# A change to a kernel

A Trainium2 kernel in raw Bass. Each change is traced through the code before it is run; then its result is given, and at the end why.

## The inputs

From the reference program:

~~~python
kernel_name = 'mk_metaformer_d2_conv_nchw128_13fca7'
~~~

The reference program's inputs, by name, type and shape:

~~~text
x: float32 [4, 128, 64, 64]
L0_conv_w_reduce: float32 [32, 128]
L0_conv_b_reduce: float32 [32]
L0_conv_w_span: float32 [392, 32]
L0_conv_b_span: float32 [392]
L0_ffn_sigma: float32 [16]
L0_ffn_phi: float32 [4096, 16]
L0_ffn_M_u: float32 [4, 3, 128, 128]
L0_ffn_M_phi_plus: float32 [4, 16, 128, 128]
L0_ffn_M_phi_minus: float32 [4, 16, 128, 128]
L0_ffn_log_weights: float32 [4]
L0_ffn_gumbel: float32 [4]
L1_conv_W_sp: float32 [16, 9]
L1_conv_b_sp: float32 [9]
L1_conv_W_o1: float32 [128, 8]
L1_conv_b_o1: float32 [8]
L1_conv_W_o2: float32 [8, 128]
L1_conv_b_o2: float32 [128]
L1_conv_W_i1: float32 [128, 8]
L1_conv_b_i1: float32 [8]
L1_conv_W_i2: float32 [8, 128]
L1_conv_b_i2: float32 [128]
L1_ffn_router_w: float32 [128, 8]
L1_ffn_router_b: float32 [8]
L1_ffn_expert_w: float32 [8, 128, 128]
L1_ffn_expert_b: float32 [8, 128]
~~~

## The kernel

This version passes the check below. Parts that the changes do not touch are left out, as marked.

~~~python
from contextlib import ExitStack
import numpy as np
import concourse.bass as bass
from concourse import mybir
F32 = mybir.dt.float32
BF16 = mybir.dt.bfloat16
ALU = mybir.AluOpType
ACT = mybir.ActivationFunctionType
AX = mybir.AxisListType
NB, C, H, W = 4, 128, 64, 64
T = H * W
P = 128
CH = 512
NCH = T // CH
NT = CH // P
# ... lines 16 to 18 left out
WP = W + 2 * PADW
RT = T // P
SLOTS = RT + KW - 1
NE = 8
# ... lines 23 to 29 stand in the diff
        self.nc, self.tag, self.ctx = nc, tag, ExitStack()
    def __enter__(self):
        return self
    def __exit__(self, *a):
        return self.ctx.__exit__(*a)
    def sb(self, name, shape, dt=F32):
        return self.ctx.enter_context(self.nc.sbuf_tensor(f"{self.tag}_{name}", shape, dt))
    def ps(self, name, shape, dt=F32):
        return self.ctx.enter_context(self.nc.psum_tensor(f"{self.tag}_{name}", shape, dt))
    def sem(self, name):
        return self.ctx.enter_context(self.nc.semaphore(f"{self.tag}_{name}"))
def split3(eng, src, tmp, hi, mid, lo, step):
    step(eng.tensor_copy(hi, src))
    step(eng.tensor_tensor(tmp, src, hi, ALU.subtract))
    step(eng.tensor_copy(mid, tmp))
    step(eng.tensor_tensor(lo, tmp, mid, ALU.subtract))
def prepare(nc, I, S):
    with Arena(nc, "prep") as A:
# ... lines 48 to 51 left out
        sg = A.sb("sg", [P, 3, KF])
# ... lines 53 to 58 left out
        mp = A.sb("mp", [P, 2, 2, KF * C])
        mu = A.sb("mu", [P, 2, 3, C])
        acc = A.sb("acc", [P, 2, KF * C])
        au = A.sb("au", [P, 3, C])
        ab = A.sb("ab", [P, KX * C])
        tmp = A.sb("tmp", [P, KX * C])
        parts = A.sb("parts", [P, 3, KX * C], BF16)
# ... lines 66 to 68 left out
        pw = A.ps("pw", [P, 512])
        pb = A.ps("pb", [1, 512])
        small_in = A.sem("small_in")
        mats_in = [A.sem(f"mats_in{k}") for k in range(2)]
# ... lines 73 to 79 left out
        parts_out = A.sem("parts_out")
# ... lines 81 to 84 left out
        def _(sp):
            sp.dma_start(lg[:, 0, :], I["lw"].partition_broadcast(P)).then_inc(small_in, 16)
            sp.dma_start(lg[:, 1, :], I["gum"].partition_broadcast(P)).then_inc(small_in, 16)
            sp.dma_start(sg[:, 0, :], I["sigma"].partition_broadcast(P)).then_inc(small_in, 16)
            sp.dma_start(wr[:], I["w_reduce"]).then_inc(small_in, 16)
            sp.dma_start(br[:], I["b_reduce"]).then_inc(small_in, 16)
            sp.dma_start(ws[:], I["w_span"]).then_inc(small_in, 16)
            sp.dma_start(bs[:], I["b_span"]).then_inc(small_in, 16)
            sp.dma_start(prio[:], I["prio"]).then_inc(small_in, 16)
            sp.dma_start(d2[:], I["d2"].rearrange("p (a b) -> p a b", a=16)).then_inc(small_in, 16)
# ... lines 95 to 105 stand in the diff
                for side in (0, WP - PADW):
                    sp.dma_start(S["XN"][b][:, side:side + PADW, :], zero[0:H, 0:PADW * C].rearrange(
                        "h (w c) -> h w c", c=C)).then_inc(out_done, 16)
                    n += 1
# ... lines 110 to 112 left out
            sp.dma_start(S["SP"][32], zero[:, 0:2 * KX]).then_inc(out_done, 16)
            sp.dma_start(S["VP"], zero[0:66, 0:NB * 66].rearrange("h (b w) -> h b w", b=NB)).then_inc(out_done, 16)
            sp.wait_ge(wc_ready, 3)
            sp.dma_start(S["WC"], wc[:]).then_inc(out_done, 16)
            sp.dma_start(S["KB"], kb[:]).then_inc(out_done, 16)
            sp.dma_start(S["D2M"], d2[:].rearrange("p a b -> p (a b)")).then_inc(out_done, 16)
            n += 5
# ... lines 120 to 127 stand in the diff
        def _(pe):
            pe.wait_ge(small_in, 16 * 9)
            pe.matmul(pw[:, 0:TAPS * NG], wr[:], ws[:], start=True, stop=True).then_inc(wprod, 1)
            pe.matmul(pb[:, 0:TAPS * NG], br[:], ws[:], start=True, stop=True).then_inc(wprod, 1)
# ... lines 132 to 139 left out
        def _(v):
# ... lines 141 to 149 left out
            v.tensor_tensor(kb[:], pb[:, 0:TAPS * NG], bs[:], ALU.add).then_inc(wc_ready, 1)
            step(v.tensor_tensor(sm[:, 2, :], lg[:, 0, :], lg[:, 1, :], ALU.add))
# ... lines 152 to 154 left out
            step(v.tensor_reduce(s1[:, 1:2], sm[:, 1, :], AX.X, ALU.add))
# ... lines 156 to 163 left out
            step(v.tensor_tensor(sm[:, 8, :], sm[:, 7, :], sm[:, 3, :], ALU.add))
            step(v.memset(mk[:], 0.0))
            for i in range(4):
                step(v.tensor_scalar(mk[:, 0:16 >> i], mk[:, 0:16 >> i], sm[:, 6, i:i + 1], None, ALU.add))
            v.tensor_tensor(d2[:], d2[:], mk[:].rearrange("p (a o) -> p a o", o=1).to_broadcast([P, 16, 4]),
                            ALU.mult).then_inc(wc_ready, 1)
            for i in range(4):
                v.wait_ge(mats_in[i % 2], 48 * (i // 2 + 1))
                wi = sm[:, 8, i:i + 1]
                for dst, src in ((acc, mp[:, i % 2]), (au, mu[:, i % 2])):
                    if i == 0:
                        last = v.tensor_scalar(dst[:], src, wi, None, ALU.mult)
                    else:
                        last = v.scalar_tensor_tensor(dst[:], src, wi, dst[:], ALU.mult, ALU.add)
# ... lines 178 to 180 left out
            for x, (op, m) in enumerate(((ALU.add, 0), (ALU.subtract, 1))):
# ... lines 182 to 186 left out
                if x:
                    v.wait_ge(parts_out, 48)
                split3(v, ab[:], tmp[:], parts[:, 0, :], parts[:, 1, :], parts[:, 2, :], step)
                v.sem_inc(parts_ready, 1)
def normalise_in(nc, I, S):
    NQ, D = NB * NCH, 4
    with Arena(nc, "lnc") as A:
# ... lines 194 to 260 left out
        def _(act):
# ... lines 262 to 267 left out
            with act.Fori(0, NQ // D) as i:
                for k in range(D):
                    act.wait_ge(x_turned, D * i + k + 1 + D)
                    act.wait_ge(outs[k], 64 * i + 64)
                    act.activation(xt[:, k], px[:, k].rearrange("p (t c) -> p t c", t=NT), ACT.Copy).then_inc(xt_ready, 1)
# ... lines 273 to 282 left out
                for k in range(D):
                    act.wait_ge(xn_turned, D * i + k + 1)
                    act.activation(xnc[:, k], pn[:, k], ACT.Copy).then_inc(xnc_ready, 1)
# ... lines 286 to 310 left out
SR = 4
HT = 25
def involution(nc, I, S):
# ... lines 314 to 323 left out
    with Arena(nc, "inv") as A:
# ... lines 325 to 348 left out
        def _(sp):
# ... lines 350 to 352 left out
            with sp.Fori(0, NQ // 4) as i:
                for c in range(4):
# ... lines 355 to 357 left out
                    for j in range(KW):
                        for r in range(2):
                            dst = X7[64 * r:64 * r + 64, j, bass.ds((i % 2) * (16 * C) + (3 + 4 * c) * C, CH)]
# ... lines 361 to 367 left out
        def _(pool):
# ... lines 369 to 373 left out
            with pool.Fori(0, NQ // 4) as i:
                for c in range(4):
                    q = 4 * i + c
                    for p, k in enumerate(pairs):
# ... lines 378 to 381 left out
                        pool.tensor_tensor(psm[:, p % SR, :], prod[:, slot(c, t0), :], prod[:, slot(c, t1), :],
                                           ALU.add).then_inc(pair_done, 1)
        @block.tensor
        def _(pe):
# ... lines 386 to 396 left out
            with pe.Fori(0, NQ // 4) as i:
                for c in range(4):
# ... lines 399 to 404 left out
                    for k, tt in enumerate(items):
# ... lines 406 to 409 left out
                        if len(tt) == 1:
                            pe.wait_ge(mul_done, M0 + TAPS * q + tt[0] + 1)
                            src = prod[:, slot(c, tt[0]), :]
                        else:
                            p = pairs.index(k)
                            pe.wait_ge(pair_done, NPAIR * q + NPAIR + p + 1)
                            src = psm[:, p % SR, :]
# ... lines 417 to 419 left out
        def _(act):
# ... lines 421 to 431 left out
            def load_xt(q, k):
                src = S["XT"].rearrange(tiles, p=P, t=NT)
                src = src[q] if isinstance(q, int) else src[bass.ds(q, 1)].rearrange("o p t c -> (o p) t c")
# ... lines 435 to 439 left out
            with act.Fori(0, NQ // 4) as i:
                for c in range(4):
# ... lines 442 to 447 left out
                    act.activation(cv[:, k], acc[:, k], ACT.Copy).then_inc(cv_ready, 1)
# ... lines 449 to 485 left out
def forward(nc, I, S):
    NU = NB * 2
    with Arena(nc, "fwd") as A:
# ... lines 489 to 495 left out
        so = A.sb("so", [P, 2, 2, HH, 2 * C])
# ... lines 497 to 502 left out
        pt = A.ps("pt", [P, 4, CH])
# ... lines 504 to 508 left out
        u_ready, turned, x1c_ready = A.sem("u_ready"), A.sem("turned"), A.sem("x1c_ready")
# ... lines 510 to 519 left out
        def _(sp):
            sp.dma_start(ident[:], I["ident"]).then_inc(const_in, 16)
            sp.dma_start(d1[:], I["d1"]).then_inc(const_in, 16)
            sp.dma_start(ph[:], I["phix"].rearrange("(q h p) k -> q h (p k)", q=P, h=16)).then_inc(const_in, 16)
            with sp.Fori(0, NU // 2) as i:
                for k in range(2):
                    sp.wait_ge(turned, 4 * (2 * i + k) + 4)
                    sp.sem_inc(passed, 1)
                    sp.wait_ge(u_ready, 2 * i + k + 1)
# ... lines 529 to 538 left out
        def _(v):
# ... lines 540 to 553 left out
            def body(n, k, more, i):
                if more:
                    v.wait_ge(u_ready, n + 2)
# ... lines 557 to 564 left out
            for n in range(2):
                v.wait_ge(f_done, 8 * NU + 2 * n + 2)
                v.tensor_copy(po[:, 1, 8 * n:8 * n + 8, :].rearrange("p h m -> p (h m)"),
                              pf[:, 2 * n + 1, 0:16 * KX]).then_inc(so_ready, 1)
        @block.scalar
        def _(act):
            act.sem_inc(turned, 8)
            act.sem_inc(x1c_ready, 4)
            act.sem_inc(u_ready, 2)
# ... lines 574 to 580 left out
            def normalise(n, k):
# ... lines 582 to 587 left out
                m.then_inc(u_ready, 1)
            def body(n, k, more, i):
                if k == 0:
                    act.wait_ge(c_out, 16 * i + 16)
                for c in range(4):
                    act.wait_ge(turned, 4 * n + c + 9)
                    dst = x1c[:, 0, :].rearrange("c (q m) -> c m q", q=P)[:, 16 * k + 4 * c:16 * k + 4 * c + 4]
                    act.activation(dst, pt[:, c, :].rearrange("c (m q) -> c m q", m=4),
                                   ACT.Copy).then_inc(x1c_ready, 1)
# ... lines 597 to 599 left out
                for c in range(4):
                    act.wait_ge(f_done, 8 * n + 2 * c + 1)
                    act.activation(so[:, 0, k, 2 * c:2 * c + 2, :].rearrange("p h m -> p (h m)"),
                                   pf[:, 2 * (c % 2), :], ACT.Copy).then_inc(so_a, 1)
                for half, ready in ((0, so_a), (1, so_ready)):
                    act.wait_ge(ready, 4 * n + 6)
                    dst = S["SF"][:, 16 * half:16 * half + 16].rearrange("b f (l y h) m -> b y (f l) (h m)", y=2, l=8)
                    dst = dst[i, k] if isinstance(i, int) else dst[bass.ds(i, 1), k].rearrange("o q m -> (o q) m")
                    act.dma_start(dst, so[:, half, k].rearrange("p h m -> p (h m)")).then_inc(
                        s_out[half][k], 16)
                if k == 1:
                    act.wait_ge(x1c_ready, 4 * n + 8)
                    dst = S["X1C"][i] if isinstance(i, int) else S["X1C"][bass.ds(i, 1)].rearrange("o c t -> (o c) t")
                    act.dma_start(dst, x1c[:, 0, :]).then_inc(c_out, 16)
            normalise(0, 0)
            units(act, body)
            for n in range(2):
                act.wait_ge(f_done, 8 * NU + 2 * n + 1)
                act.activation(po[:, 0, 8 * n:8 * n + 8, :].rearrange("p h m -> p (h m)"),
                               pf[:, 2 * n, 0:16 * KX], ACT.Copy).then_inc(so_a, 1)
# ... lines 620 to 629 left out
        def _(pe):
# ... lines 631 to 639 left out
            def body(n, k, more, i):
                pe.wait_ge(u_ready, n + 3)
# ... lines 642 to 657 left out
def filters(nc, I, S):
    with Arena(nc, "flt") as A:
        sp_ = A.sb("sp", [P, 2, 2, 2 * KX])
# ... lines 661 to 663 left out
        parts = A.sb("parts", [KX, 2, 3, 2, 2 * NF2], BF16)
        pv = A.ps("pv", [KX, 2, 2, 256])
        loads = [A.sem(f"loads{k}") for k in range(2)]
# ... lines 667 to 671 left out
        def _(sp):
            for f in range(NF1):
# ... lines 674 to 676 left out
                sp.dma_start(sp_[:, k, 0], spx[f]).then_inc(loads[k], 16)
                sp.dma_start(sp_[:, k, 1], spx[16 + f]).then_inc(loads[k], 16)
                sp.dma_start(fw[:, k], I["fw"][f].rearrange("b (p s f) -> b p s f", p=2, s=4)[:, :, 0:2]).then_inc(loads[k], 16)
        @block.tensor
        def _(pe):
            for f in range(NF1):
                k = f % 2
                pe.wait_ge(loads[k], 48 * (f // 2) + 48)
                if f >= 2:
                    pe.wait_ge(chain, 4 * (f - 1))
                for x in range(2):
                    for part in range(2):
                        m = pe.matmul(pv[:, k, x], sp_[:, k, part, x * KX:x * KX + KX],
                                      fw[:, k, part].rearrange("b s f -> b (s f)"), start=part == 0, stop=part == 1)
                m.then_inc(v_done, 1)
        @block.vector
        def _(v):
# ... lines 694 to 698 left out
            for f in range(NF1):
# ... lines 700 to 703 left out
                split3(v, pv[:, k], tmp[:], parts[:, k, 0], parts[:, k, 1], parts[:, k, 2], step)
                v.sem_inc(parts_ready, 1)
        @block.scalar
        def _(act):
            for f in range(NF1):
                k = f % 2
                act.wait_ge(parts_ready, f + 1)
                for s in range(3):
                    act.dma_start(S["VS"][s, f].rearrange("k x c f -> k x (c f)"), parts[:, k, s]).then_inc(outs[k], 16)
            for k in range(2):
                act.wait_ge(outs[k], 48 * ((NF1 + 1 - k) // 2))
V_PARTS, A_PARTS = (0, 0, 1, 0, 1, 2), (0, 1, 0, 2, 1, 0)
# ... lines 716 to 731 stand in the diff
        in_v = [A.sem(f"in_v{k}") for k in range(2)]
        in_s = [A.sem(f"in_s{k}") for k in range(2)]
# ... lines 734 to 740 stand in the diff
                return ap[i]
            n = len(ap.shape)
            names = [f"x{k}" for k in range(n)]
            return ap[bass.ds(i, 1)].rearrange(f"{' '.join(names)} -> ({names[0]} {names[1]}) {' '.join(names[2:])}")
        @block.gpsimd
        def _(sp):
# ... lines 747 to 753 stand in the diff
                                 one(S["VS"][part], f).rearrange("k x c f -> k (x c f)")).then_inc(in_v[k], 16)
                sp.dma_start(F[:, k].rearrange("b p s f -> b (p s f)"), one(I["fw"], f)).then_inc(in_s[k], 16)
                for part in range(2):
                    src = S["SF"].rearrange("n f b m -> f b n m")
                    sp.dma_start(Ss[:, k, part], one(src, f + 16 * part)).then_inc(in_s[k], 16)
            load(0, 0)
            load(1, 1)
# ... lines 761 to 768 stand in the diff
                sp.wait_ge(in_s[k], 48 * (NF1 // 2 + 1))
        @block.tensor
        def _(pe):
            def second_step(f, k, unit):
# ... lines 773 to 901 stand in the diff
        F = A.sb("f", [P, 2, 3, P])
        to = A.sb("to", [P, 2, 2, 2 * CH])
        pt = A.ps("pt", [P, 2, 2, 2 * CH])
        loads = [A.sem(f"loads{k}") for k in range(2)]
# ... lines 906 to 908 left out
        def f_loop(eng, body):
            with eng.Fori(0, NF1 // 2) as i:
                for k in range(2):
                    body(2 * i + k, k, i)
            body(NF1 - 1, 0, NF1 // 2)
        def at(ap, f):
            return ap[f] if isinstance(f, int) else ap[bass.ds(f, 1)].rearrange("o p m -> (o p) m")
        @block.gpsimd
        def _(pool):
            def body(f, k, i):
                pool.wait_ge(t_done, 2 * f + 2)
                pool.dma_start(Y[:, k].rearrange("p x c m -> p (x c m)"),
                               at(S["YD"].rearrange("f p r e -> f p (r e)"), f)).then_inc(loads[k], 16)
                pool.dma_start(F[:, k].rearrange("p s b -> p (s b)"), at(I["fi"], f)).then_inc(loads[k], 16)
            f_loop(pool, body)
        @block.tensor
        def _(pe):
            pe.sem_inc(t_done, 4)
            def body(f, k, i):
                pe.wait_ge(loads[k], 32 * i + 32)
                for c, free in ((0, tr), (1, ti)):
                    pe.wait_ge(free, f + 1)
                    for x in range(2):
                        for part, w in enumerate(((0, 2), (1, 0))[c]):
                            m = pe.matmul(pt[:, k, c, CH * x:CH * x + CH], F[:, k, w, :], Y[:, k, x, part, :],
                                          start=part == 0, stop=part == 1)
                    m.then_inc(t_done, 1)
            f_loop(pe, body)
        @block.scalar
        def _(act):
            act.sem_inc(tr, 2)
# ... lines 940 to 942 left out
            def body(f, k, i):
                act.wait_ge(t_out[k], 32 * i + 32)
                act.wait_ge(t_done, 2 * f + 5)
                act.activation(to[:, k, 0, :], pt[:, k, 0, :], ACT.Copy).then_inc(tr, 1)
            f_loop(act, body)
        @block.vector
        def _(v):
            def body(f, k, i):
                v.wait_ge(t_out[k], 32 * i + 32)
                v.wait_ge(t_done, 2 * f + 6)
                v.tensor_copy(to[:, k, 1, :], pt[:, k, 1, :]).then_inc(ti, 1)
            f_loop(v, body)
        @block.sync
        def _(sp):
            def body(f, k, i):
                for c, ready in ((0, tr), (1, ti)):
                    sp.wait_ge(ready, f + 3)
                    sp.dma_start(at(S["TD"], f + 16 * c), to[:, k, c, :]).then_inc(t_out[k], 16)
            f_loop(sp, body)
            for k in range(2):
                sp.wait_ge(t_out[k], 32 * (NF1 // 2 + 1 - k) + 32)
def tokens_back(nc, I, S, X):
    HB = 32
    D = 4
    with Arena(nc, "bck") as A:
        d2 = A.sb("d2", [P, 64])
        Tt = A.sb("t", [P, D, 2 * NB * C])
        px = A.ps("px", [P, 2, 8, 64])
        const_in = A.sem("const_in")
        loads = [A.sem(f"loads{k}") for k in range(D)]
# ... lines 973 to 980 left out
        def _(pool):
            src = S["TD"][0:32].rearrange("f (l h) m -> h (f l) m", l=4)
            with pool.Fori(0, HB // D) as i:
                for k in range(D):
                    pool.wait_ge(x_done, D * i + k + 1)
                    pool.dma_start(Tt[:, k], src[bass.ds(D * i + k, 1)].rearrange("o q m -> (o q) m")).then_inc(loads[k], 16)
        @block.tensor
        def _(pe):
            pe.sem_inc(x_done, D)
            pe.wait_ge(const_in, 32)
            with pe.Fori(0, HB // D) as i:
                for k in range(D):
                    pe.wait_ge(loads[k], 16 * i + 16)
# ... lines 994 to 998 left out
        def _(v):
            v.sem_inc(x_added, 2)
            v.wait_ge(const_in, 32)
            with v.Fori(0, HB // D) as i:
                for k in range(D):
# ... lines 1004 to 1006 left out
                    v.tensor_tensor(xs, px[:, k % 2].rearrange("c (x b) q -> c x b q", x=2), xs, ALU.add).then_inc(x_added, 1)
def ln_tensor(pe, onesm, src, pm, pvar, sq, s, n, credit=0, depth=2):
    for j in range(depth):
        pe.wait_ge(s["src"], depth * n + j + 1 + credit)
        pe.wait_ge(s["d"], depth * n + j + 1)
        pe.matmul(pm[:, j], onesm[:], src(j), start=True, stop=True).then_inc(s["mean"], 1)
# ... lines 1013 to 1016 left out
def ln_vector(v, src, pm, d, sd, out, s, n, depth=2):
    for j in range(depth):
        v.wait_ge(s["mean"], depth * n + j + 1)
        v.wait_ge(s["out"], depth * n + j + 1)
        v.tensor_tensor(d[:, j], src(j), pm[:, j], ALU.subtract).then_inc(s["d"], 1)
# ... lines 1022 to 1024 left out
def ln_scalar(act, d, sq, sd, pvar, eps, s, n, depth=2):
# ... lines 1026 to 1033 left out
    for j in range(depth):
        act.wait_ge(s["sd"], depth * n + j + 1 + depth)
        act.activation(sd[:, j], sd[:, j], ACT.Exp, scale=-0.5).then_inc(s["rs"], 1)
def ln_sems(A, tag):
    return {k: A.sem(f"{tag}_{k}") for k in ("src", "mean", "d", "sq", "var", "sd", "rs", "out")}
def second_norm(nc, I, X, XN, pool4):
    NQ, D = NB * NCH, 4
    with Arena(nc, "ln2") as A:
# ... lines 1042 to 1054 left out
        def _(pool):
            pool.memset(onesm[:], 1.0 / C).then_inc(set_up, 1)
            pool.memset(eps[:], EPS_C).then_inc(set_up, 1)
            pool.sem_inc(s["src"], NQ)
# ... lines 1059 to 1078 left out
def gates(nc, I, XN, pool4, cosp, ci):
    with Arena(nc, "gat") as A:
# ... lines 1081 to 1090 left out
        ps = A.ps("ps", [P, 512])
# ... lines 1092 to 1096 left out
        def _(sp):
            for dst, name in ((wsp, "W_sp"), (bsp, "b_sp"), (wo1, "W_o1"), (bo1, "b_o1"), (wo2, "W_o2"),
                              (wi1, "W_i1"), (bi1, "b_i1"), (wi2, "W_i2"), (bi2, "b_i2")):
                sp.dma_start(dst[:], I[name]).then_inc(w_in, 16)
# ... lines 1101 to 1127 left out
        def _(pe):
# ... lines 1129 to 1133 left out
            pe.matmul(ps[0:8, 16:16 + NB], wi1[:], gap[:], start=True, stop=True).then_inc(pe_done, 1)
# ... lines 1135 to 1140 left out
def image(nc, S, XN, ci):
    with Arena(nc, "img") as A:
# ... lines 1143 to 1155 left out
        def _(act):
            for q in range(NB * NCH):
# ... lines 1158 to 1160 left out
                act.activation(vr[:, q % 4], pv[:, q % 4], ACT.Copy).then_inc(vr_ready, 1)
# ... lines 1162 to 1170 left out
def experts(nc, I, S, X, cosp, out):
    GR = 2048
    NGR, GC, GT = NB * T // GR, GR // CH, GR // P
    NCHAIN = 20
    NM = NE - 2
    with Arena(nc, "moe") as A:
# ... lines 1177 to 1203 left out
        def _(sp):
            for dst, src in ((ident[:], I["ident"]), (ew[:], I["expert_w"]), (rw[:], I["router_w"]),
                             (rb[:], I["router_b"].partition_broadcast(P)), (prio[:], I["prio8"])):
                sp.dma_start(dst, src).then_inc(const_in, 16)
# ... lines 1208 to 1210 left out
            dst = out.rearrange("b c (h n m) -> b h n c m", h=2, n=GC)
# ... lines 1212 to 1219 left out
        def _(pool):
# ... lines 1221 to 1225 left out
            pool.sem_inc(s["src"], 1)
# ... lines 1227 to 1231 left out
            with pool.Fori(0, NGR) as i:
                pool.wait_ge(conv_done, GC * i + GC)
                for ti in range(3):
                    src = rows[bass.ds(i // 2, 1), bass.ds((i % 2) * 32 + ti, 32), :]
                    for tj in range(3):
                        pool.dma_start(v9[3 * ti + tj:3 * ti + tj + 1], src[:, :, tj:tj + W]).then_inc(v9_in, 16)
        @block.tensor
        def _(pe):
# ... lines 1240 to 1251 left out
            with pe.Fori(0, NGR) as i:
# ... lines 1253 to 1256 left out
                for h in range(GC // 2):
                    for j in range(2):
                        n = 2 * h + j
                        pe.wait_ge(s["src"], GC * i + n + 1)
# ... lines 1261 to 1283 left out
        def _(act):
# ... lines 1285 to 1287 left out
            with act.Fori(0, NGR) as i:
                act.wait_ge(conv_done, GC * i + GC)
                act.activation(cs[:], cosp[:, bass.ds(i // 2, 1), :].rearrange("p o c -> p (o c)"), ACT.Copy).then_inc(cs_ready, 1)
# ... lines 1291 to 1295 left out
                for t in range(GT):
                    act.wait_ge(lg_done, (GT + 1) * i + t + 2)
                    act.wait_ge(yt_used, GT * i + max(t, 2))
                    for k in range(2):
                        act.activation(yt[:, t % 3, k], ex[:, 2 * (t % 3) + k, 0:C], ACT.Identity,
                                       scale=gb[:, 7, t, 4 * k:4 * k + 1]).then_inc(begun, 1)
                    if t == 0:
                        act.wait_ge(gt_turned, i + 1)
                        act.activation(gt[:], pl[:, P:2 * P], ACT.Copy).then_inc(gt_ready, 1)
        @block.vector
        def _(v):
# ... lines 1307 to 1339 left out
            def finish_chunk(i, n):
                v.wait_ge(yt_used, GT * i + 4 * n + 4 + 2)
                v.wait_ge(outs[n % 2], 16 * (GC // 2 * i + n // 2) + 16)
                v.tensor_tensor(fin[:, n % 2], x3[:, n], pf[:], ALU.add).then_inc(fin_ready, 1)
            with v.Fori(0, NGR) as i:
                for h in range(GC // 2):
                    for n in (2 * h, 2 * h + 1):
                        v.wait_ge(conv_done, GC * i + n + 1 + GC)
                        v.tensor_tensor(x3[:, n], X[:, bass.ds(i * GR + n * CH, CH)], pf[:], ALU.add).then_inc(s["src"], 1)
                    v.wait_ge(s["src"], GC * i + 2 * h + 3)
                    ln_vector(v, lambda j: x3[:, 2 * h + j], pm, d, sd, lambda j: z[:, 2 * h + j], s, (GC // 2) * i + h)
                gate(i)
                for t in range(GT):
                    v.wait_ge(lg_done, (GT + 1) * i + t + 2)
                    for m in range(NM):
                        k, e = m % 2, m // 2 + 1
                        src, ge = ex[:, 2 * (t % 3) + k, C * e:C * e + C], gb[:, 7, t, 4 * k + e:4 * k + e + 1]
# ... lines 1357 to 1360 left out
                        v.scalar_tensor_tensor(yt[:, t % 3, k], src, ge, yt[:, t % 3, k],
                                               ALU.mult, ALU.add).then_inc(mixed, 1)
# ... lines 1363 to 1378 left out
def tables():
    a, bl = np.arange(NA), np.arange(8)
    d1 = np.zeros((NA, 8, 2, 16, 8))
    th = 2 * np.pi * np.outer(a, np.arange(17)) / 32
    for k in bl:
        d1[:, k, 0, :, k] = np.cos(th[:, 0:16])
        d1[:, k, 1, 0, k] = np.cos(th[:, 16])
        d1[:, k, 1, 1:, k] = -np.sin(th[:, 1:16])
    b, f2 = np.arange(P), np.arange(NF2)
    fw = np.zeros((NF1, P, 2, 4, NF2))
    fi = np.zeros((NF1, NF2, 3, P))
    for f1 in range(NF1):
        f = f1 + 32 * f2
        for z in range(2):
            t = 2 * np.pi * (np.outer(b + z, f) % 4096) / 4096
            c, s = np.cos(t), np.sin(t)
            fw[f1, :, 0, 2 * z:2 * z + 2] = np.stack([c, -s], 1)
            if f1 not in (0, 16):
                fw[f1, :, 1, 2 * z:2 * z + 2] = np.stack([s, c], 1)
        t = 2 * np.pi * (np.outer(f, b) % 4096) / 4096
        w = (1.0 if f1 in (0, 16) else 2.0) / 4096
        fi[f1] = np.stack([np.cos(t), np.sin(t), -np.sin(t)], 1) * w
    d2 = np.zeros((32, 4, NA, 4))
    for k in range(4):
        d2[0:17, k, :, k] = np.cos(2 * np.pi * np.outer(np.arange(17), a) / 32)
        d2[17:, k, :, k] = -np.sin(2 * np.pi * np.outer(np.arange(1, 16), a) / 32)
    return {
        "ident": np.eye(P), "d1": d1.reshape(P, 2 * P), "fw": fw.reshape(NF1, P, 8 * NF2),
        "fi": fi.reshape(NF1, NF2, 3 * P), "d2": d2.reshape(P, 64),
        "prio": np.tile(np.array([4.0, 3.0, 2.0, 1.0]), (P, 1)),
        "prio8": np.tile(np.arange(8.0, 0.0, -1.0), (P, 1)),
    }
def delta():
    d = np.zeros((T, 2), np.float32)
    d[0:2, 0] = 1.0
    d[2, 1] = 1.0
    return d
def layout(a):
    g = np.ascontiguousarray
    r = {
# ... lines 1419 to 1426 stand in the diff
        "b_i2": a["L1_conv_b_i2"].reshape(-1, 1), "router_w": a["L1_ffn_router_w"], "router_b": a["L1_ffn_router_b"],
        "expert_w": a["L1_ffn_expert_w"].transpose(1, 0, 2).reshape(C, NE * C), "expert_b": a["L1_ffn_expert_b"],
    }
    return {k: g(v) for k, v in r.items()}
def build(nc, I, out, stages):
    def dram(name, shape, dt=F32):
        return nc.dram_tensor(name, shape, dt).ap()
    S = {
        "XN": dram("s_xn", [NB, H, WP, C]), "XT": dram("s_xt", [NB * T, C]),
        "XNC": dram("s_xnc", [NB * NCH, C, CH]), "X1": dram("s_x1", [NB * T, C]),
        "X1C": dram("s_x1c", [NB, C, T]), "SF": dram("s_sf", [NB, 33, P, 2 * C]), "SP": dram("s_sp", [33, P, 2 * KX]),
        "WC": dram("s_wc", [P, TAPS * NG]), "KB": dram("s_kb", [1, TAPS * NG]), "D2M": dram("s_d2m", [P, 64]),
        "AS": dram("s_as", [2, 3, KX, C, C], BF16), "VP": dram("s_vp", [66, NB, 66]),
        "VS": dram("s_vs", [3, NF1, KX, 2, 2, NF2], BF16),
        "YD": dram("s_yd", [NF1, NF2, 16, C]), "TD": dram("s_td", [33, P, 2 * NB * C]),
    }
    for f in stages:
        f(nc, I, S, out) if f is layer_one else f(nc, I, S)
def kernel(**inputs):
    import concourse.bacc as bacc
    from concourse.bass_utils import run_bass_kernel_spmd
    nc = bacc.Bacc("TRN2", target_bir_lowering=False, num_devices=1)
    arrays, I = {}, {}
    for name, a in layout({k: np.asarray(v) for k, v in inputs.items()}).items():
        arrays[f"in_{name}"] = a
        I[name] = nc.dram_tensor(f"in_{name}", a.shape, mybir.dt.from_np(a.dtype), kind="ExternalInput").ap()
    for name, a in tables().items():
        a = a.astype(np.float32)
        arrays[f"table_{name}"] = a
        I[name] = nc.dram_tensor(f"table_{name}", a.shape, F32, kind="ExternalInput").ap()
# ... lines 1457 to 1460 left out
~~~

## The check

Each version is built for the chip and then run in the instruction-level simulator with its race detector on. The run must end, and the outputs must be finite and agree with the reference within bounds. A version can fail by a data race, a semaphore race, a deadlock, NaN or inf, wrong values, a read of memory that it has not written, or a refusal by the build. The simulator fills memory that was never written with NaN and refuses most reads of bytes that still belong to an earlier tile.

## Change 1, to the kernel above

~~~diff
--- before.py
+++ after.py
@@ -23,7 +23,7 @@
 KF = 16
 KX = KF + 2
 NF1, NF2, NA = 17, 128, 16
-FT = 32
+FT = 64
 EPS_C, EPS_T = 1e-6, 1e-5
 class Arena:
     def __init__(self, nc, tag):
@@ -95,11 +95,11 @@
             for i in range(4):
                 if i > 1:
                     sp.wait_ge(mats_used, i - 1)
-                sp.dma_start(mp[:, i % 2, 0, :].rearrange("d (k e) -> d k e", k=KF),
-                             I["Mpp"][i].rearrange("k d e -> d k e")).then_inc(mats_in[i % 2], 16)
-                sp.dma_start(mp[:, i % 2, 1, :].rearrange("d (k e) -> d k e", k=KF),
-                             I["Mpm"][i].rearrange("k d e -> d k e")).then_inc(mats_in[i % 2], 16)
-                sp.dma_start(mu[:, i % 2], I["Mu"][i].rearrange("k d e -> d k e")).then_inc(mats_in[i % 2], 16)
+                sp.dma_start(mp[:, i % 2, 0, :].rearrange("e (k d) -> e k d", k=KF),
+                             I["Mpp"][i].rearrange("k e d -> e k d")).then_inc(mats_in[i % 2], 16)
+                sp.dma_start(mp[:, i % 2, 1, :].rearrange("e (k d) -> e k d", k=KF),
+                             I["Mpm"][i].rearrange("k e d -> e k d")).then_inc(mats_in[i % 2], 16)
+                sp.dma_start(mu[:, i % 2], I["Mu"][i].rearrange("k e d -> e k d")).then_inc(mats_in[i % 2], 16)
             sp.wait_ge(zero_ready, 1)
             n = 0
             for b in range(NB):
@@ -120,8 +120,8 @@
             for x in range(2):
                 sp.wait_ge(parts_ready, x + 1)
                 for s in range(3):
-                    sp.dma_start(S["AS"][x, s].rearrange("k d e -> d k e"), parts[:, s, :].rearrange(
-                        "d (k e) -> d k e", k=KX)).then_inc(parts_out, 16)
+                    sp.dma_start(S["AS"][x, s].rearrange("k e d -> e k d"), parts[:, s, :].rearrange(
+                        "e (k d) -> e k d", k=KX)).then_inc(parts_out, 16)
             sp.wait_ge(parts_out, 96)
             sp.wait_ge(out_done, 16 * n)
         @block.tensor
@@ -716,16 +716,18 @@
 KROWS = KX * len(V_PARTS)
 def spectrum(nc, I, S):
     NTL = NF2 // FT
-    UF = 12 * NB
+    NUN = 2 * NTL
+    NPR = C // 8
+    UB = 3 * NB
     with Arena(nc, "spc") as A:
         AS = A.sb("as", [KROWS, 2, C, C], BF16)
         V = A.sb("v", [KROWS, 2, 2, 2, NF2], BF16)
-        G = A.sb("g", [P, FT, 4, C])
-        U = A.sb("u", [P, 2, NF2 * UF + 32])
+        G = A.sb("g", [P, C, 2, FT])
+        U = A.sb("u", [P, 2, 3, 3, NB, NF2])
         Ss = A.sb("s", [P, 2, 2, NB, 2 * C])
         F = A.sb("f", [P, 2, 2, 4, NF2])
-        yo = A.sb("yo", [P, 8, C])
-        pg = A.ps("pg", [P, 4, 512])
+        yo = A.sb("yo", [P, 2, FT // 4, C])
+        pg = A.ps("pg", [P, 2, 2, 512])
         pu = A.ps("pu", [P, 2, 512])
         py = A.ps("py", [P, 2, 4, C])
         as_in = A.sem("as_in")
@@ -734,7 +736,7 @@
         u_done, u_ready = A.sem("u_done"), A.sem("u_ready")
         g_done, ga, gd = A.sem("g_done"), A.sem("ga"), A.sem("gd")
         y_done, ya, yd = A.sem("y_done"), A.sem("ya"), A.sem("yd")
-        y_out, pad_ready = A.sem("y_out"), A.sem("pad_ready")
+        y_out = [A.sem(f"y_out{k}") for k in range(2)]
         block = A.ctx.enter_context(nc.Block())
         def one(ap, i):
             if isinstance(i, int):
@@ -747,7 +749,7 @@
             for g, part in enumerate(A_PARTS):
                 for x in range(2):
                     sp.dma_start(AS[KX * g:KX * g + KX, x].rearrange("k e d -> k (e d)"),
-                                 S["AS"][x, part].rearrange("k d e -> k (d e)")).then_inc(as_in, 16)
+                                 S["AS"][x, part].rearrange("k e d -> k (e d)")).then_inc(as_in, 16)
             def load(f, k):
                 for g, part in enumerate(V_PARTS):
                     sp.dma_start(V[KX * g:KX * g + KX, k].rearrange("k x c f -> k (x c f)"),
@@ -761,8 +763,8 @@
             with sp.Fori(0, NF1 // 2) as i:
                 for k in range(2):
                     f = 2 * i + k
-                    sp.wait_ge(u_done, 3 * NB * (f + 1))
-                    sp.wait_ge(g_done, 32 * NTL * (f + 1))
+                    sp.wait_ge(u_done, UB * (f + 1))
+                    sp.wait_ge(g_done, NPR * NUN * (f + 1))
                     load((f + 2) % NF1, k)
             for k in range(2):
                 sp.wait_ge(in_v[k], 96 * (NF1 // 2 + 1))
@@ -773,129 +775,131 @@
                 b, g = divmod(unit, 3)
                 ph = 0 if g == 1 else 1
                 fo = 2 if g == 0 else 0
-                n = 3 * NB * f + unit
-                pe.wait_ge(u_ready, n + 1)
+                pe.wait_ge(u_ready, UB * f + unit + 1)
                 for part in range(2):
                     m = pe.matmul(pu[:, unit % 2, 0:2 * NF2], Ss[:, k, part, b, ph * C:ph * C + C],
                                   F[:, k, part, fo:fo + 2].rearrange("b s f -> b (s f)"),
                                   start=part == 0, stop=part == 1)
                 m.then_inc(u_done, 1)
-            def make_g(f, k, t):
-                n = NTL * f + t
-                for j in range(32):
-                    pe.wait_ge(ga if j % 2 == 0 else gd, 16 * n + j // 2 + 1)
-                    for e in range(4):
-                        for x in range(2):
-                            m = pe.matmul(pg[:, j % 4, 128 * e + 64 * x:128 * e + 64 * x + 64],
-                                          AS[:, x, :, 4 * j + e],
-                                          V[:, k, x, :, FT * t:FT * t + FT], start=True, stop=True)
+            def make_g(f, k, t, x, last):
+                n = NUN * f + 2 * t + x
+                for p in range(NPR):
+                    pe.wait_ge(ga if p % 2 == 0 else gd, NPR // 2 * n + p // 2 + 1)
+                    for e in range(8):
+                        m = pe.matmul(pg[:, p % 2, e // 4, 2 * FT * (e % 4):2 * FT * (e % 4) + 2 * FT],
+                                      AS[:, x, 8 * p + e, :], V[:, k, x, :, FT * t:FT * t + FT], start=True, stop=True)
                     m.then_inc(g_done, 1)
-            def make_y(f, k, t):
-                n = NTL * f + t
-                if t == 0:
-                    pe.wait_ge(u_ready, 3 * NB * (f + 1) + 2)
-                pe.wait_ge(ga, 16 * n + 18)
-                pe.wait_ge(gd, 16 * n + 18)
-                for g in range(8):
-                    if g % 4 == 0:
-                        pe.wait_ge(ya if g == 0 else yd, n + 1)
-                    for c, base in enumerate((8, 2, 6, 0)):
-                        for j in range(4):
-                            fr = FT * t + 4 * g + j
-                            w = U[:, k, UF * fr + NB * base:UF * fr + NB * base + 32]
-                            m = pe.matmul(py[32 * j:32 * j + 32, g // 4, g % 4, :], w, G[:, 4 * g + j, c, :],
-                                          start=c == 0, stop=c == 3, skip_group_check=True)
-                    if g % 4 == 3:
-                        m.then_inc(y_done, 1)
+                    if not last and p in (4, 9, NPR - 1):
+                        second_step(f + 1, 1 - k, 3 * (2 * t + x) + (4, 9, NPR - 1).index(p))
+            def make_y(f, k, t, x):
+                n = NUN * f + 2 * t + x
+                if t == 0 and x == 0:
+                    pe.wait_ge(u_ready, UB * (f + 1) + 2)
+                pe.wait_ge(ga, NPR // 2 * (n + 1) + 1)
+                pe.wait_ge(gd, NPR // 2 * (n + 1) + 1)
+                g0 = 1 - x
+                for h in range(FT // 16):
+                    if x == 0:
+                        pe.wait_ge(yd if h < 2 else ya, FT // 16 * (NTL * f + t) + h + (1 if h < 2 else -1))
+                    else:
+                        pe.wait_ge(ya if h < 2 else yd, FT // 16 * (NTL * f + t) + h + (3 if h < 2 else 1))
+                    for g in range(4 * h, 4 * h + 4):
+                        for c in range(2):
+                            for j in range(4):
+                                w = U[:, k, g0:g0 + 2, 1 - c:3 - c, :, FT * t + 4 * g + j]
+                                m = pe.matmul(py[32 * j:32 * j + 16, h % 2, g % 4, :], w.rearrange("d g s b -> d g (s b)"),
+                                              G[:, :, c, 4 * g + j], start=c == 0, stop=c == 1, skip_group_check=True)
+                    m.then_inc(y_done, 1)
             pe.wait_ge(in_s[0], 48)
-            for unit in range(3 * NB):
+            for unit in range(UB):
                 second_step(0, 0, unit)
             pe.wait_ge(as_in, 16 * 12)
-            pe.wait_ge(pad_ready, 1)
             def body(f, k, i, last):
                 pe.wait_ge(in_v[k], 96 * (f // 2) + 96 if isinstance(f, int) else 96 * i + 96)
+                if not last:
+                    pe.wait_ge(in_s[1 - k], 48 * i + 48 + 48 * k)
                 for t in range(NTL):
-                    if not last:
-                        if t == 0:
-                            pe.wait_ge(in_s[1 - k], 48 * i + 48 + 48 * k)
-                        for unit in range(3 * t, 3 * t + 3):
-                            second_step(f + 1, 1 - k, unit)
-                    make_g(f, k, t)
-                    make_y(f, k, t)
+                    for x in range(2):
+                        make_g(f, k, t, x, last)
+                        make_y(f, k, t, x)
             with pe.Fori(0, NF1 // 2) as i:
                 for k in range(2):
                     body(2 * i + k, k, i, False)
             body(NF1 - 1, 0, NF1 // 2, True)
-        def g_out(j):
-            return G[:, :, :, 4 * j:4 * j + 4].rearrange("d f c e -> d e c f")
-        def g_in(j):
-            return pg[:, j % 4, :].rearrange("d (e c f) -> d e c f", e=4, c=4)
+        def g_out(n, p):
+            return G[:, 8 * p:8 * p + 8].rearrange("d e c f -> d (e c f)")
+        def g_in(p):
+            return pg[:, p % 2].rearrange("d o m -> d (o m)")
         def f_loop(eng, body):
             with eng.Fori(0, NF1 // 2) as i:
                 for k in range(2):
                     body(2 * i + k, k, False)
             body(NF1 - 1, 0, True)
+        NH = FT // 16
         @block.scalar
         def _(act):
             act.sem_inc(u_ready, 2)
-            act.sem_inc(ga, 2)
-            act.sem_inc(gd, 2)
-            act.sem_inc(ya, 1)
-            act.sem_inc(yd, 1)
+            act.sem_inc(ga, 1)
+            act.sem_inc(gd, 1)
+            act.sem_inc(ya, 2)
+            act.sem_inc(yd, 2)
             act.sem_inc(y_done, 1)
-            act.sem_inc(y_out, 64)
+            act.sem_inc(y_out[0], 64)
+            act.sem_inc(y_out[1], 64)
             def u_out(f, k, unit):
                 b, g = divmod(unit, 3)
-                act.wait_ge(u_done, 3 * NB * f + unit + 1)
-                dst = U[:, k, 0:NF2 * UF].rearrange("d (f s b) -> d b s f", s=12, b=NB)[:, b]
-                src = pu[:, unit % 2, 0:2 * NF2]
-                act.activation(dst[:, 2 * g], src[:, NF2:], ACT.Copy, scale=-1.0)
-                act.activation(dst[:, 2 * g + 1], src[:, 0:NF2], ACT.Copy)
-                act.activation(dst[:, 2 * g + 6:2 * g + 8], src.rearrange("d (s f) -> d s f", s=2),
-                               ACT.Copy).then_inc(u_ready, 1)
-            for unit in range(3 * NB):
+                act.wait_ge(u_done, UB * f + unit + 1)
+                src = pu[:, unit % 2, 0:2 * NF2].rearrange("d (s f) -> d s f", s=2)
+                act.activation(U[:, k, g, 0, b], src[:, 1], ACT.Copy, scale=-1.0)
+                act.activation(U[:, k, g, 1:3, b], src, ACT.Copy).then_inc(u_ready, 1)
+            for unit in range(UB):
                 u_out(0, 0, unit)
             def body(f, k, last):
                 for t in range(NTL):
-                    n = NTL * f + t
-                    if not last:
-                        act.wait_ge(y_done, 2 * NTL * f + 1)
-                        for unit in range(3 * t, 3 * t + 3):
-                            u_out(f + 1, 1 - k, unit)
-                    act.wait_ge(y_done, 2 * n + 1)
-                    for j in range(0, 32, 2):
-                        act.wait_ge(g_done, 32 * n + j + 1)
-                        act.activation(g_out(j), g_in(j), ACT.Copy).then_inc(ga, 1)
-                    act.wait_ge(y_out, 64 * n + 64)
-                    act.wait_ge(y_done, 2 * n + 2)
-                    act.activation(yo[:, 0:4, :], py[:, 0], ACT.Copy).then_inc(ya, 1)
+                    for x in range(2):
+                        n = NUN * f + 2 * t + x
+                        act.wait_ge(y_done, NH * n + 1)
+                        for p in range(0, NPR, 2):
+                            act.wait_ge(g_done, NPR * n + p + 1)
+                            act.activation(g_out(n, p), g_in(p), ACT.Copy).then_inc(ga, 1)
+                            if not last and p in (4, 10):
+                                u_out(f + 1, 1 - k, 3 * (2 * t + x) + (4, 10).index(p))
+                        if not last:
+                            u_out(f + 1, 1 - k, 3 * (2 * t + x) + 2)
+                        if x == 0:
+                            act.wait_ge(y_out[t], 64 * f + 64)
+                            for h in range(NH):
+                                act.wait_ge(y_done, NH * n + h + 2)
+                                act.activation(yo[:, t, 4 * h:4 * h + 4, :], py[:, h % 2], ACT.Copy).then_inc(ya, 1)
             f_loop(act, body)
         @block.vector
         def _(v):
-            v.memset(U[:, :, NF2 * UF:], 0.0).then_inc(pad_ready, 1)
             def body(f, k, last):
                 for t in range(NTL):
-                    n = NTL * f + t
-                    v.wait_ge(y_done, 2 * n + 1)
-                    for j in range(1, 32, 2):
-                        v.wait_ge(g_done, 32 * n + j + 1)
-                        v.tensor_copy(g_out(j), g_in(j)).then_inc(gd, 1)
-                    v.wait_ge(y_out, 64 * n + 64)
-                    v.wait_ge(y_done, 2 * n + 3)
-                    v.tensor_copy(yo[:, 4:8, :], py[:, 1]).then_inc(yd, 1)
+                    for x in range(2):
+                        n = NUN * f + 2 * t + x
+                        v.wait_ge(y_done, NH * n + 1)
+                        for p in range(1, NPR, 2):
+                            v.wait_ge(g_done, NPR * n + p + 1)
+                            v.tensor_copy(g_out(n, p), g_in(p)).then_inc(gd, 1)
+                        if x == 1:
+                            for h in range(NH):
+                                v.wait_ge(y_done, NH * n + h + 2)
+                                v.wait_ge(ya, NH * (NTL * f + t) + h + 3)
+                                y = yo[:, t, 4 * h:4 * h + 4, :]
+                                v.tensor_tensor(y, py[:, h % 2], y, ALU.add).then_inc(yd, 1)
             f_loop(v, body)
         @block.sync
         def _(sp):
             dst = S["YD"].rearrange("f (t g j) r e -> f t j r g e", t=NTL, j=4)
             def body(f, k, last):
                 for t in range(NTL):
-                    n = NTL * f + t
-                    sp.wait_ge(ya, n + 2)
-                    sp.wait_ge(yd, n + 2)
+                    sp.wait_ge(yd, NH * (NTL * f + t + 1) + 2)
                     for j in range(4):
-                        sp.dma_start(one(dst[:, t, j], f), yo[32 * j:32 * j + 16]).then_inc(y_out, 16)
+                        sp.dma_start(one(dst[:, t, j], f), yo[32 * j:32 * j + 16, t]).then_inc(y_out[t], 16)
             f_loop(sp, body)
-            sp.wait_ge(y_out, 64 * NF1 * NTL + 64)
+            for t in range(NTL):
+                sp.wait_ge(y_out[t], 64 * NF1 + 64)
 def inverse(nc, I, S):
     with Arena(nc, "ivs") as A:
         Y = A.sb("y", [P, 2, 2, 2, CH])
@@ -1419,8 +1423,8 @@
         "x": a["x"].reshape(NB, C, T), "w_reduce": a["L0_conv_w_reduce"], "b_reduce": a["L0_conv_b_reduce"].reshape(-1, 1),
         "w_span": a["L0_conv_w_span"].reshape(NG, TAPS, 32).transpose(2, 1, 0).reshape(32, -1),
         "b_span": a["L0_conv_b_span"].reshape(NG, TAPS).T.reshape(1, -1),
-        "sigma": a["L0_ffn_sigma"], "phix": np.concatenate([a["L0_ffn_phi"], delta()], 1), "Mu": a["L0_ffn_M_u"], "Mpp": a["L0_ffn_M_phi_plus"],
-        "Mpm": a["L0_ffn_M_phi_minus"], "lw": a["L0_ffn_log_weights"], "gum": a["L0_ffn_gumbel"],
+        "sigma": a["L0_ffn_sigma"], "phix": np.concatenate([a["L0_ffn_phi"], delta()], 1), "Mu": a["L0_ffn_M_u"].transpose(0, 1, 3, 2),
+        "Mpp": a["L0_ffn_M_phi_plus"].transpose(0, 1, 3, 2), "Mpm": a["L0_ffn_M_phi_minus"].transpose(0, 1, 3, 2), "lw": a["L0_ffn_log_weights"], "gum": a["L0_ffn_gumbel"],
         "W_sp": a["L1_conv_W_sp"], "b_sp": a["L1_conv_b_sp"].reshape(-1, 1), "W_o1": a["L1_conv_W_o1"],
         "b_o1": a["L1_conv_b_o1"].reshape(-1, 1), "W_o2": a["L1_conv_W_o2"], "b_o2": a["L1_conv_b_o2"],
         "W_i1": a["L1_conv_W_i1"], "b_i1": a["L1_conv_b_i1"].reshape(-1, 1), "W_i2": a["L1_conv_W_i2"],
~~~

### Trace

1. The diff in order.
- `FT` goes from 32 to 64, so NTL=2.
- `prepare`: `mp`, `mu` and `parts` are loaded and stored with partition e and free (k d), and `S["AS"]` becomes k e d.
- `spectrum` sizes: NUN=4, NPR=16, UB=12. G, U, yo and pg get new shapes, and `y_out` becomes two semaphores.
- The AS load and the waits before `load` change.
- PE: `make_g` and `make_y` work per (t, x), and the second steps sit inside `make_g`.
- ACT: new `g_out`, `g_in` and `u_out`, initial credits ga 1, gd 1, ya 2, yd 2, y_done 1 and y_out 64 each, and the x=0 copy of py.
- DVE: the pad memset is gone, and an x=1 add into yo is new.
- SP: stores per t on `y_out[t]`.
- `layout`: `Mu`, `Mpp` and `Mpm` swap their last two axes.

2. Space per partition in bytes: AS 65536, V 2048, G 128·2·64·4=65536, U 2·3·3·4·128·4=36864, Ss 16384, F 8192, yo 2·16·128·4=16384. The sum is 210944. The old sum was 65536+2048+65536+49408+16384+8192+4096=211200. The new sum is smaller and is below about 208 KiB. PSUM: pg 4 banks, pu 2, py 2, which is 8. Both fit.

3. Is the transposition consistent? The host swaps to (e, d), `mp` gets `"k e d -> e k d"`, `parts` is stored as k e d, and AS row k holds (e d). The stationary operand `AS[:, x, 8 * p + e, :]` has free index d, so the output partition is d, as before with `AS[:, x, :, 4 * j + e]`. The visible mixing is elementwise. Closed for the printed lines.

4. `make_g`: the output `pg[:, p % 2, e // 4, 128*(e%4) : +128]` takes a moving operand of [108, 2, 64], which is 128 columns. e=0..3 fill bank half 0 and e=4..7 fill half 1. `g_out` is 8·2·64=1024 contiguous floats in order (e c f), and `g_in` is 1024 floats over two banks in the same order. The layouts match.

5. U semantics. Old slots: 2g is -im, 2g+1 is re, and 2g+6 and 2g+7 are re and im. Old bases 8, 2, 6, 0 for (x, c) give g=1,2 with (re, im), g=1,2 with (-im, re), g=0,1 with (re, im), and g=0,1 with (-im, re). New: `g0 = 1 - x` and `1 - c:3 - c` over (-im, re, im) select the same. (s b) merges because s steps 512 and b steps 128 with count 4. M is 16, and the order (g s b) gives the 16 rows r. The x=0 and x=1 halves are now added by DVE. Values close.

6. pg handshake. ga starts at 1 and gains 8 per n. For p=0 PE waits ga ≥ 8n+1, so all earlier even copies are done. For p=2 it waits for 8n+2, the copy of p=0. At p=14 the wait is 8n+8, the copy of p=12. gd behaves the same for odd p. `make_y` waits for 8(n+1)+1 on both, which is all of G. G is rewritten only after y_done ≥ 4n+1, and y_done is 1+4n after `make_y` n-1. Closed.

7. Second steps. u_ready starts at 2, and running unit u waits for u+1, which means unit u-2 was copied. PE issues after p=4, 9 and 15. ACT takes the units after its p=4 and p=10 copies and after its loop. With n=0: PE does p=0..4 and then unit 0, while ACT copies p=4 and then waits for u_done 13, which that unit supplies. PE at p=6 waits for ga ≥ 4, already supplied by the copy of p=4. No cycle. U[1-k] was last read by `make_y` of f-1, behind y_done ≥ 16f+1. The last f runs with `last` True on PE and ACT alike. Closed.

8. py readers. With m = 2f+t, ACT reads `py[:, h % 2]` for x=0, h=0..3. ya starts at 2, so the copy for h brings ya to 4m+h+3. DVE waits `ya` ≥ 4m+h+3, which agrees with that credit of 2. DVE's add for h brings yd to 4m+h+3. SP waits yd ≥ 4(m+1)+2, which is all four. yo reuse: ACT waits y_out[t] ≥ 64f+64, the stores of f-1. yo is ordered.

9. py writer, x=0, h=0 and 1. PE waits yd ≥ 4m+1 and 4m+2. Bank 0 was last read by DVE with h=2 of m-1, which brings yd to 4(m-1)+5 = 4m+1. Bank 1 gives 4m+2. Correct.

10. py writer, x=0, h=2 and 3. The line is `pe.wait_ge(yd if h < 2 else ya, ... + h + (1 if h < 2 else -1))`, so h=2 waits ya ≥ 4m+1. Bank 0 was just written for h=0, and ACT's copy of it brings ya to 4m+3. Before that copy ya is already 4m+2. Numbers at m=0: `act.sem_inc(ya, 2)` gives 2, the h=2 wait is ≥ 1, and the h=3 wait is ≥ 2. Both pass with no copy done. At m=1 the value is at least 6 once the first group is copied, and the waits are 5 and 6. At the last m=33 ya is 134 before the group, and the waits are 133 and 134. Neither ever orders the current group.

11. Does another wait order it? Between h=0 and h=2 PE performs only the matmuls of h=1 and the yd wait for h=1. At m=0 that is yd ≥ 2, which is the credit. G was complete before h=0. ACT's copy of h=0 waits y_done ≥ 4n+2, raised by PE after h=0, and its only completion signal is ya. Nothing PE waits on follows that copy. So the h=2 matmuls into bank 0, with `start=c == 0`, and ACT's read of `py[:, 0]` are unordered. They touch the same bytes in all four quadrants. The Trainium skill's PSUM page names a TensorE write with a ScalarE read in one bank and quadrant as a collision unless a semaphore guards it.

12. x=1, h=0 and 1: waits of ya ≥ 4m+3 and 4m+4, against the 4m+5 and 4m+6 that the copies of h=2 and h=3 give. These are also two short, but `make_y` first waits for ga increments of x=1, which ACT issues after its x=0 copies on its strict FIFO queue. That covers this place. h=2 and 3 wait yd ≥ 4m+3 and 4m+4, which are the correct DVE adds.

13. Unwritten rows. The matmuls now write `py[32*j:32*j+16]`, yet ACT and DVE read all 128 partitions. Rows 32j+16..32j+31 get no write in this stage. SP stores only `yo[32 * j:32 * j + 16, t]`, so the rows never reach DRAM. Whether the bytes are NaN or left by an earlier stage's PSUM tensors depends on lines left out. This is a second possible fault, met at the same ACT copy.

14. Weighing. The unguarded reuse of py banks by h=2 and h=3 is present for every m on every schedule, since the wait values sit at or below what ya has before the group's first copy. It is an ordering fault even if the copy usually wins on time. The half-written quadrants rank second. The forecast is a data race between the PE write and the ACT read of py.

Verdict before the run: it fails with a data race (chance of passing: 6 in 100).

### Result

The version was refused by the build.

~~~text
AssertionError: matmul: the stationary operand (lhsT) lowers to [[9216, 128], [1536, 2], [128, 8]], which must be a [K, M] pattern with exactly one free dimension (got 3 dims including the partition dim); slice or rearrange lhsT so its free dims merge (the compiler back end: "RHS AP can only have one free dimension")
  line 772, in spectrum: @block.tensor
  line 827, in _: body(2 * i + k, k, i, False)
  line 824, in body: make_y(f, k, t, x)
  line 810, in make_y: m = pe.matmul(py[32 * j:32 * j + 16, h % 2, g % 4, :], w.rearrange("d g s b -> d g (s b)"),
~~~

## Trying a fix

The message gives the stationary slice as g step 1536 count 2, then (s b) step 128 count 8. Two of three s slots cover 1024 words, not 1536, so g cannot merge; U's nine-slot shape set this off. Twelve slots would merge, but add 12288 bytes to 210944, past about 208 KiB. Instead take five consecutive slots from 3*g0+1-c: M=20 at step 128, with wanted rows 0-7 and 12-19 and surplus rows 8-11. Stores then need two pieces, 128 counts per t and f. Rows 20-31 of each quadrant, which step 13 notes as read, need one memset. Steps 10 to 12 also hold: for x=0, h=2 and 3 need ya at least 4m+h+1; x=1, h=0 and 1 get their exact 4m+h+5.

~~~diff
--- before.py
+++ after.py
@@ -738,4 +738,5 @@
         y_done, ya, yd = A.sem("y_done"), A.sem("ya"), A.sem("yd")
         y_out = [A.sem(f"y_out{k}") for k in range(2)]
+        pad_ready = A.sem("pad_ready")
         block = A.ctx.enter_context(nc.Block())
         def one(ap, i):
@@ -801,12 +802,13 @@
                 for h in range(FT // 16):
                     if x == 0:
-                        pe.wait_ge(yd if h < 2 else ya, FT // 16 * (NTL * f + t) + h + (1 if h < 2 else -1))
+                        pe.wait_ge(yd if h < 2 else ya, FT // 16 * (NTL * f + t) + h + 1)
                     else:
-                        pe.wait_ge(ya if h < 2 else yd, FT // 16 * (NTL * f + t) + h + (3 if h < 2 else 1))
+                        pe.wait_ge(ya if h < 2 else yd, FT // 16 * (NTL * f + t) + h + (5 if h < 2 else 1))
                     for g in range(4 * h, 4 * h + 4):
                         for c in range(2):
                             for j in range(4):
-                                w = U[:, k, g0:g0 + 2, 1 - c:3 - c, :, FT * t + 4 * g + j]
-                                m = pe.matmul(py[32 * j:32 * j + 16, h % 2, g % 4, :], w.rearrange("d g s b -> d g (s b)"),
+                                r0 = NB * (3 * g0 + 1 - c)
+                                w = U[:, k].rearrange("d g s b f -> d (g s b) f")[:, r0:r0 + 5 * NB, FT * t + 4 * g + j]
+                                m = pe.matmul(py[32 * j:32 * j + 5 * NB, h % 2, g % 4, :], w,
                                               G[:, :, c, 4 * g + j], start=c == 0, stop=c == 1, skip_group_check=True)
                     m.then_inc(y_done, 1)
@@ -815,4 +817,5 @@
                 second_step(0, 0, unit)
             pe.wait_ge(as_in, 16 * 12)
+            pe.wait_ge(pad_ready, 1)
             def body(f, k, i, last):
                 pe.wait_ge(in_v[k], 96 * (f // 2) + 96 if isinstance(f, int) else 96 * i + 96)
@@ -868,5 +871,5 @@
                             u_out(f + 1, 1 - k, 3 * (2 * t + x) + 2)
                         if x == 0:
-                            act.wait_ge(y_out[t], 64 * f + 64)
+                            act.wait_ge(y_out[t], 128 * f + 64)
                             for h in range(NH):
                                 act.wait_ge(y_done, NH * n + h + 2)
@@ -875,4 +878,5 @@
         @block.vector
         def _(v):
+            v.memset(py[:], 0.0).then_inc(pad_ready, 1)
             def body(f, k, last):
                 for t in range(NTL):
@@ -897,8 +901,10 @@
                     sp.wait_ge(yd, NH * (NTL * f + t + 1) + 2)
                     for j in range(4):
-                        sp.dma_start(one(dst[:, t, j], f), yo[32 * j:32 * j + 16, t]).then_inc(y_out[t], 16)
+                        for g in range(2):
+                            r0 = 32 * j + 12 * g
+                            sp.dma_start(one(dst[:, t, j, 8 * g:8 * g + 8], f), yo[r0:r0 + 8, t]).then_inc(y_out[t], 16)
             f_loop(sp, body)
             for t in range(NTL):
-                sp.wait_ge(y_out[t], 64 * NF1 + 64)
+                sp.wait_ge(y_out[t], 128 * NF1 + 64)
 def inverse(nc, I, S):
     with Arena(nc, "ivs") as A:
~~~

Every stationary slice becomes one pattern of step 128 and count 20; its highest slot is 8, inside the nine. SBUF stays at 210944 bytes. The raised waits count copies whose own matmuls come earlier on PE, so no cycle arises. The initial 64 on each y_out is kept, with eight stores adding 128. What remains is whether the detector accepts the one memset for rows 20-31, and any fault outside spectrum that the refusal hid; both look moderate. Chance of passing: 77 in 100.

The patched version passed the check.

The run confirms that the patched version builds and passes; it was not run on a chip. The run shows the refusal cured and reports no `py` race; that change 1 had that race rests on arithmetic, and no run tested the raised waits or the memset alone, so "need one memset" is unproven. Raising 3 to 5 adds no order, since step 12's `ga` wait covers it. "Every stationary slice" holds only for `U`'s. Surplus rows and twice the YD stores are the price.

## Why change 1 failed

The deciding rule comes from the build itself: lhsT must be a [K, M] pattern with exactly one free dimension, so each outer axis has to continue where the inner ones end. Before the change `make_y` sliced one run of 32 neighbouring columns from `U`, in which every slot pair that the product needs was stored side by side, so nothing had to merge.

On a chip. The build refuses this version, so no program exists and nothing reaches a chip.

The trace in hindsight. Step 5 left out the deciding check. It rightly merged s and b and closed on "Values close" without setting g's step beside them, though `w.rearrange("d g s b -> d g (s b)")` itself leaves two free axes. The values did match; the form of the operand did not.

Step 14 is wrong in rank: a build refusal precedes any race. The race of steps 10 and 11 was never run, but its arithmetic holds, and the patched version replaces -1 by `+ h + 1`, so h=2 waits for `ya` ≥ 4m+3, the copy of h=0. The rows of step 13 that no matmul writes are cleared there by `v.memset(py[:], 0.0)`, and PE waits on `pad_ready`. No run shows whether they would have failed without it.

To carry over. When a change gives a matmul's stationary operand a multi-axis slice, write the step and count of every free axis and check that each outer step equals the inner step times its count, because this build accepts only one free dimension there.
